# A change to a kernel

A Trainium2 kernel in raw Bass. Each change is traced through the code before it is run; then its result is given, and at the end why.

## The inputs

The reference program's inputs, by name, type and shape:

~~~text
x: float32 [4, 512, 512]
itok_BxS_13_99985: int32 [4, 512]
ctx_2048: float32 [4, 512, 512]
g_xattn: float32 [1]
g_ffn: float32 [1]
L0_ffn_weight: float32 [512, 512]
L0_ffn_bias: float32 [512]
~~~

## The kernel

This version passes the check below.

~~~python
import concourse.bass as bass
from concourse import mybir
from contextlib import ExitStack
def routed_swiglu_and_int8_ffn(nc, x, token_ids, ctx, g_xattn, g_ffn, ffn_weight, ffn_bias, out):
    f32, f16, bf16 = mybir.dt.float32, mybir.dt.float16, mybir.dt.bfloat16
    i32, i16 = mybir.dt.int32, mybir.dt.int16
    ALU, ACT, AX = mybir.AluOpType, mybir.ActivationFunctionType, mybir.AxisListType
    P = 128
    B, S, D = x.shape
    N = B * S
    E = ctx.shape[0]
    VOCAB = 25000
    PER_EXPERT = VOCAB // E
    C = N // P
    K = D // P
    NT = N // P + E - 1
    EPS = 1e-5
    QMAX = 127.0
    ROUND = 1.5 * 2.0 ** 23
    XN_SCALE = 2.0 ** 10
    UNITS = E * K
    x_rows = x.rearrange("b s d -> (b s) d")
    out_rows = out.rearrange("b s d -> (b s) d")
    es = ExitStack()
    with es:
        def sb(name, shape, dt):
            return es.enter_context(nc.sbuf_tensor(name, shape, dt))
        def sem(name):
            return es.enter_context(nc.semaphore(name))
        ids = sb("ids", [P, C], i32)
        ge = sb("ge", [P, E + 1, C], bf16)
        onehot = sb("onehot", [P, E, C], bf16)
        before = sb("before", [P, P], bf16)
        ones_bf = sb("ones_bf", [P, P], bf16)
        ones_f = sb("ones_f", [P, P], f32)
        ident = sb("ident", [P, P], f32)
        ident_bf = sb("ident_bf", [P, P], bf16)
        iota_lane = sb("iota_lane", [P, P], f32)
        iota_tile = sb("iota_tile", [P, NT], f32)
        token_no = sb("token_no", [P, C], f32)
        keep = sb("keep", [P, E, C], f32)
        counts = sb("counts", [P, 2, E, C], f32)
        upto = sb("upto", [P, E, C], f32)
        tiles_i = sb("tiles_i", [P, 2, E], i32)
        tiles_to = sb("tiles_to", [P, E], f32)
        first_tile = sb("first_tile", [P, E], f32)
        rank_a = sb("rank_a", [P, E, C], f32)
        rank_b = sb("rank_b", [P, E, C], f32)
        slot_f = sb("slot_f", [P, C], f32)
        slot = sb("slot", [P, C], i32)
        lane_i = sb("lane_i", [P, C], i32)
        tile_i = sb("tile_i", [P, C], i32)
        lane_hot = sb("lane_hot", [P, C, P], f16)
        tile_hot = sb("tile_hot", [P, C, NT], f32)
        tile_tok = sb("tile_tok", [P, C, NT], f16)
        past = sb("past", [P, E - 1, NT], f32)
        tile_expert = sb("tile_expert", [P, NT], i32)
        gather_row = sb("gather_row", [P, NT], i32)
        no_token = sb("no_token", [P, NT], f32)
        scatter_row = sb("scatter_row", [P, NT], i32)
        ctx_sb = sb("ctx_sb", [P, E, K, D], f32)
        ctx_sq = sb("ctx_sq", [P, K * D], bf16)
        row_norm = sb("row_norm", [P, E + 1], f32)
        norm_top = sb("norm_top", [P, 8], f32)
        pow2 = sb("pow2", [P, 8], f32)
        inv_w, w_scale, inv_h, a_scale, y_scale = (pow2[:, n:n + 1] for n in range(5))
        wt = sb("wt", [P, E * 2 * K * D], f16)
        gates = sb("gates", [P, 4], f32)
        half = sb("half", [P, 1], f32)
        half_silu = sb("half_silu", [P, 1], f32)
        ffn_sb = sb("ffn_sb", [P, K, D], f32)
        ffn_max = sb("ffn_max", [P, K], f32)
        ffn_step = sb("ffn_step", [P, K], f32)
        ffn_inv = sb("ffn_inv", [P, K], f32)
        ffn_round = sb("ffn_round", [P, K, D], f32)
        ffn_diag = sb("ffn_diag", [P, K, P], f32)
        ffn_t = sb("ffn_t", [P, K, D], bf16)
        step_row = sb("step_row", [P, D], f32)
        bias_in = sb("bias_in", [P, D], f32)
        bias_row = sb("bias_row", [P, D], f32)
        xg = sb("xg", [P, NT, D], f32)
        two = {}
        for name, dt in [("xn", f32), ("s", f32), ("a", f32), ("x1", f32), ("xc", f32), ("t", f32),
                         ("x1b", f32), ("yt", f32), ("o", f32), ("xcopy", f32), ("sq1_out", bf16), ("sq2_out", bf16),
                         ("xhi", f16), ("xlo", f16), ("ahi", f16), ("alo", f16), ("q", bf16)]:
            two[name] = [sb(f"{name}{b}", [P, D], dt) for b in range(2)]
        small = [sb(f"small{b}", [P, 14], f32) for b in range(2)]
        row_now = [sb(f"row_now{b}", [P, 1], i32) for b in range(2)]
        def col(b, n, w=1):
            return small[b][:, n:n + w]
        SUM1, NM1, SQ1, VE1, RS1, SUM2, NM2, SQ2, VE2, RS2, AMAX, XS, REC, RTOT = range(14)
        bank = {n: es.enter_context(nc.psum_tensor(f"ps_{n}", [P, D], f32))
                for n in ("xT", "h", "aT", "y", "q", "acc", "u0", "u1")}
        UNIT_BANKS = [bank[n] for n in ("h", "aT", "y", "u0", "u1")]
        ids_in, gates_in, ffn_in = sem("ids_in"), sem("gates_in"), sem("ffn_in")
        ctx_in = [sem(f"ctx_in{e}") for e in range(E)]
        consts = sem("consts")
        route = sem("route")
        tile_hot_done = sem("tile_hot_done")
        ranked, slotted = sem("ranked"), sem("slotted")
        tanh_done = sem("tanh_done")
        squared, squared_half = sem("squared"), sem("squared_half")
        norm, norm_pe = sem("norm"), sem("norm_pe")
        unit_t, unit_hi, unit_lo = sem("unit_t"), sem("unit_hi"), sem("unit_lo")
        ffn_maxed, ffn_stepped, ffn_inverse = sem("ffn_maxed"), sem("ffn_stepped"), sem("ffn_inverse")
        ffn_rounded, ffn_tr, ffn_ready = sem("ffn_rounded"), sem("ffn_tr"), sem("ffn_ready")
        bias_ready, step_row_ready = sem("bias_ready"), sem("step_row_ready")
        gathered_first = [sem(f"gathered{n}") for n in range(7)]
        gathered_rest = sem("gathered_rest")
        names = ("sum1 nm1 sq1 ve1 rs1 xn_ready xT_ready xhi_ready xlo_ready h_ready silu_ready a_ready "
                 "aT_ready ahi_ready alo_ready y_ready x1_ready nm2 xc_ready sq2 ve2 rs2 amax_ready "
                 "step_ready rec_ready rtot_ready t_ready tT_ready q_ready acc_ready yt_ready "
                 "x1b_ready o_ready row_ready")
        R = {n: sem(n) for n in names.split()}
        last_o_ready = sem("last_o_ready")
        scattered = [sem("scattered0"), sem("scattered1")]
        def after(eng, s, n):
            if not (isinstance(n, int) and n <= 0):
                eng.wait_ge(s, n)
        EARLY = len(gathered_first)
        LOOP0, LOOP1, LAST = 6, 16, NT + 5
        assert (LOOP1 - LOOP0) % 2 == 0 and LOOP1 + 2 <= NT
        def steps(eng, stages):
            for i in range(LOOP0):
                stages(i, i)
            with eng.Fori(0, (LOOP1 - LOOP0) // 2) as pair:
                for u in range(2):
                    stages(pair * 2 + (LOOP0 + u), LOOP0 + u)
            for i in range(LOOP1, LAST):
                stages(i, i)
        def exists(t):
            return not isinstance(t, int) or 0 <= t < NT
        block = es.enter_context(nc.Block())
        @block.sync
        def _(sp):
            sp.dma_start(ids[:, :], token_ids.rearrange("b s -> (b s)").rearrange("(p c) -> p c", c=C))\
              .then_inc(ids_in, 16)
            for e in range(E):
                sp.dma_start(ctx_sb[:, e, :, :], ctx[e, :, :].rearrange("(c p) j -> p c j", p=P))\
                  .then_inc(ctx_in[e], 16)
            sp.dma_start(ffn_sb[:, :, :], ffn_weight.rearrange("(c p) j -> p c j", p=P)).then_inc(ffn_in, 16)
            sp.dma_start(bias_in[:, :], ffn_bias.rearrange("(a d) -> a d", a=1).to_broadcast([P, D]))\
              .then_inc(ffn_in, 16)
        @block.gpsimd
        def _(gp):
            gp.memset(before[:, :], 1.0).then_inc(consts, 1)
            gp.memset(ident[:, :], 0.0).then_inc(consts, 1)
            gp.memset(keep[:, :, :], 1.0).then_inc(consts, 1)
            gp.memset(ones_bf[:, :], 1.0).then_inc(consts, 1)
            gp.iota(token_no[:, :], [[1, C]], base=1, channel_multiplier=C,
                    allow_small_or_imprecise_dtypes=True).then_inc(consts, 1)
            gp.wait_ge(consts, 3)
            gp.affine_select(out=before[:, :], in_=before[:, :], compare_op=ALU.is_gt, fill=0.0, base=0,
                             pattern=[[1, P]], channel_multiplier=-1).then_inc(consts, 1)
            gp.affine_select(out=keep[:, :, :], in_=keep[:, :, :], compare_op=ALU.not_equal, fill=0.0,
                             base=0, pattern=[[0, E], [1, C]], channel_multiplier=0).then_inc(consts, 1)
            gp.iota(iota_lane[:, :], [[1, P]], base=0, channel_multiplier=0,
                    allow_small_or_imprecise_dtypes=True).then_inc(consts, 1)
            gp.iota(iota_tile[:, :], [[1, NT]], base=0, channel_multiplier=0,
                    allow_small_or_imprecise_dtypes=True).then_inc(consts, 1)
            gp.affine_select(out=ident[:, :], in_=ident[:, :], compare_op=ALU.not_equal, fill=1.0, base=0,
                             pattern=[[-1, P]], channel_multiplier=1).then_inc(consts, 1)
            gp.memset(ones_f[:, :], 1.0).then_inc(consts, 1)
            gp.memset(half[:, :], -0.5).then_inc(consts, 1)
            gp.wait_ge(consts, 10)
            gp.tensor_copy(ident_bf[:, :], ident[:, :]).then_inc(consts, 1)
            def gather(t):
                s = gathered_first[t] if t < EARLY else gathered_rest
                gp.indirect_dma_start(xg[:, t, :], None, x_rows,
                                      bass.IndirectOffsetOnAxis(ap=gather_row[:, t:t + 1], axis=0))\
                  .then_inc(s, 16)
            def x_rstd(t, b):
                after(gp, R["ve1"], t + 1)
                gp.tensor_tensor(col(b, RS1), col(b, VE1), half[:, :], ALU.pow).then_inc(R["rs1"], 1)
            gp.wait_ge(consts, 12)
            gp.wait_ge(route, 16)
            for t in range(NT):
                gather(t)
                if t in (3, 5):
                    x_rstd((t - 3) // 2, (t - 3) // 2)
            def stages(i, ip):
                drained = isinstance(i, int) and i - 5 >= NT - 2
                if exists(i - 5) and not drained:
                    after(gp, R["o_ready"], i - 5 + 1)
                    after(gp, R["row_ready"], i - 5 + 1)
                t, b = i - 3, (ip - 3) % 2
                if exists(t):
                    if isinstance(t, int) and t == 0:
                        gp.wait_ge(bias_ready, 1)
                    after(gp, R["x1_ready"], t + 1)
                    gp.tensor_tensor(two["x1b"][b][:, :], two["x1"][b][:, :], bias_row[:, :], ALU.add)\
                      .then_inc(R["x1b_ready"], 1)
                if exists(i - 5):
                    rows = row_now[(ip - 5) % 2][:, :]
                    if drained:
                        gp.wait_ge(last_o_ready, i - 5 - (NT - 2) + 1)
                        rows = scatter_row[:, i - 5:i - 4]
                    gp.indirect_dma_start(out_rows, bass.IndirectOffsetOnAxis(ap=rows, axis=0),
                                          two["o"][(ip - 5) % 2][:, :], None, bounds_check=N - 1,
                                          oob_is_err=False).then_inc(scattered[(ip - 5) % 2], 16)
                t, b = i - 2, ip % 2
                if exists(t):
                    after(gp, R["ve2"], t + 1)
                    gp.tensor_tensor(col(b, RS2), col(b, VE2), half[:, :], ALU.pow).then_inc(R["rs2"], 1)
                t, b = i - 4, ip % 2
                if exists(t) and not (isinstance(t, int) and t >= NT - 2):
                    if isinstance(t, int) and t == 0:
                        gp.wait_ge(route, 18)
                    if not (isinstance(t, int) and t < 2):
                        gp.wait_ge(scattered[b], 8 * (t - b))
                    after(gp, R["yt_ready"], t + 1)
                    after(gp, R["x1b_ready"], t + 1)
                    gp.tensor_tensor(two["o"][b][:, :], two["yt"][b][:, :], two["x1b"][b][:, :], ALU.add)\
                      .then_inc(R["o_ready"], 1)
                    gp.tensor_copy(row_now[b][:, :], scatter_row[:, bass.ds(t, 1)]).then_inc(R["row_ready"], 1)
                t, b = i + 2, ip % 2
                if exists(t):
                    x_rstd(t, b)
            steps(gp, stages)
            gp.wait_ge(scattered[0], 16 * ((NT + 1) // 2))
            gp.wait_ge(scattered[1], 16 * (NT // 2))
        @block.scalar
        def _(act):
            act.dma_start(gates[:, 0:1], g_xattn.rearrange("(a n) -> a n", a=1).to_broadcast([P, 1]))\
               .then_inc(gates_in, 16)
            act.dma_start(gates[:, 1:2], g_ffn.rearrange("(a n) -> a n", a=1).to_broadcast([P, 1]))\
               .then_inc(gates_in, 16)
            act.wait_ge(gates_in, 32)
            act.activation(gates[:, 2:4], gates[:, 0:2], ACT.Tanh).then_inc(tanh_done, 1)
            def square_ctx(e, chunks):
                act.wait_ge(ctx_in[e], 16)
                after(act, squared, e)
                act.activation(ctx_sq[:, 0:chunks * D], ctx_sb[:, e, 0:chunks, :].rearrange("p c j -> p (c j)"),
                               ACT.Square, accum_out=row_norm[:, e:e + 1]).then_inc(squared, 1)
            def x_sum(t, b):
                if isinstance(t, int) and t < EARLY:
                    act.wait_ge(gathered_first[t], 16)
                elif isinstance(t, int) and t == EARLY:
                    act.wait_ge(gathered_rest, 16 * (NT - EARLY))
                act.activation(two["xcopy"][b][:, :], xg[:, bass.ds(t, 1), :].rearrange("p a d -> p (a d)"),
                               ACT.Copy, accum_out=col(b, SUM1)).then_inc(R["sum1"], 1)
            def x_square(t, b):
                after(act, R["nm1"], t + 1)
                act.activation(two["sq1_out"][b][:, :], two["xcopy"][b][:, :], ACT.Square, bias=col(b, NM1),
                               accum_out=col(b, SQ1)).then_inc(R["sq1"], 1)
            def x_high(t, b):
                after(act, R["xT_ready"], t + 1)
                after(act, R["h_ready"], t - 1)
                act.activation(two["xhi"][b][:, :], bank["xT"][:, :], ACT.Copy).then_inc(R["xhi_ready"], 1)
            for e in range(E - 1):
                square_ctx(e, K)
            x_sum(0, 0)
            x_square(0, 0)
            square_ctx(E - 1, K // 2)
            x_sum(1, 1)
            x_high(0, 0)
            x_square(1, 1)
            act.wait_ge(consts, 12)
            act.activation(half_silu[:, :], half[:, :], ACT.Silu)
            act.wait_ge(norm, 6)
            for n in range(UNITS):
                e, j = n // K, n % K
                act.wait_ge(unit_t, n + 1)
                o = ((e * 2 + 0) * K + j) * D
                act.activation(wt[:, o:o + D], UNIT_BANKS[n % len(UNIT_BANKS)][:, :], ACT.Copy,
                               scale=w_scale).then_inc(unit_hi, 1)
            act.wait_ge(norm, 9)
            def stages(i, ip):
                t, b = i + 2, ip % 2
                if exists(t):
                    x_sum(t, b)
                t, b = i - 2, ip % 2
                if exists(t):
                    after(act, R["nm2"], t + 1)
                    act.activation(two["xc"][b][:, :], two["x1"][b][:, :], ACT.Identity, bias=col(b, NM2))\
                       .then_inc(R["xc_ready"], 1)
                t, b = i, ip % 2
                if exists(t):
                    after(act, R["h_ready"], t + 1)
                    act.activation(two["s"][b][:, :], bank["h"][:, :], ACT.Silu, scale=inv_h)\
                       .then_inc(R["silu_ready"], 1)
                t, b = i + 1, (ip + 1) % 2
                if exists(t):
                    x_high(t, b)
                t, b = i - 2, ip % 2
                if exists(t):
                    after(act, R["xc_ready"], t + 1)
                    act.activation(two["sq2_out"][b][:, :], two["xc"][b][:, :], ACT.Square,
                                   accum_out=col(b, SQ2)).then_inc(R["sq2"], 1)
                t, b = i, ip % 2
                if exists(t):
                    after(act, R["aT_ready"], t + 1)
                    after(act, R["y_ready"], t - 1)
                    act.activation(two["ahi"][b][:, :], bank["aT"][:, :], ACT.Copy, scale=a_scale)\
                       .then_inc(R["ahi_ready"], 1)
                if isinstance(i, int) and i == 3:
                    for m in range(2):
                        act.wait_ge(ffn_tr, m + 1)
                        act.activation(ffn_t[:, 2 * m:2 * m + 2, :].rearrange("p c j -> p (c j)"),
                                       bank[("u0", "u1")[m]][:, :].bitcast(i16), ACT.Copy).then_inc(ffn_ready, 1)
                t, b = i - 3, (ip - 3) % 2
                if exists(t):
                    after(act, R["tT_ready"], t + 1)
                    after(act, R["acc_ready"], t - 1)
                    act.activation(two["q"][b][:, :], bank["q"][:, 0:D // 2].bitcast(i16), ACT.Copy)\
                       .then_inc(R["q_ready"], 1)
                t, b = i + 2, ip % 2
                if exists(t):
                    x_square(t, b)
            steps(act, stages)
        @block.tensor
        def _(pe):
            pe.wait_ge(consts, 6)
            pe.wait_ge(route, 2)
            acc = bank["acc"]
            hot = onehot[:, :, :].rearrange("p e c -> p (e c)")
            pe.matmul(acc[:, 0:E * C], before[:, :], hot, start=True, stop=True)
            pe.matmul(acc[:, E * C:2 * E * C], ones_bf[:, :], hot, start=True, stop=True).then_inc(ranked, 1)
            pe.wait_ge(consts, 10)
            def unit(n):
                e, j = n // K, n % K
                pe.wait_ge(ctx_in[e], 16)
                if n >= len(UNIT_BANKS):
                    pe.wait_ge(unit_lo, n - len(UNIT_BANKS) + 1)
                ps = UNIT_BANKS[n % len(UNIT_BANKS)]
                for c in range(K):
                    mm = pe.transpose(ps[:, c * P:(c + 1) * P], ctx_sb[:, e, c, j * P:(j + 1) * P], ident[:, :])
                mm.then_inc(unit_t, 1)
            for n in range(len(UNIT_BANKS)):
                unit(n)
            pe.wait_ge(route, 15)
            for c in range(C):
                mm = pe.matmul(acc[:, 256:256 + NT], lane_hot[:, c, :], tile_tok[:, c, :],
                               start=(c == 0), stop=(c == C - 1))
            mm.then_inc(slotted, 1)
            def turn(bank_out, src):
                for c in range(K):
                    mm = pe.transpose(bank_out[:, c * P:(c + 1) * P], src[:, c * P:(c + 1) * P], ident[:, :])
                return mm
            def turn_x(t, b):
                after(pe, R["xn_ready"], t + 1)
                after(pe, R["xlo_ready"], t)
                turn(bank["xT"], two["xn"][b]).then_inc(R["xT_ready"], 1)
            turn_x(0, 0)
            pe.wait_ge(norm, 1)
            pe.transpose(bank["q"][0:1, 0:P], norm_top[:, 0:1], ident[:, :]).then_inc(norm_pe, 1)
            pe.wait_ge(norm, 2)
            pe.wait_ge(consts, 12)
            pe.matmul(bank["q"][:, 256:257], ones_f[0:1, :], norm_top[0:1, 1:2], start=True, stop=True)\
              .then_inc(norm_pe, 1)
            for n in range(len(UNIT_BANKS), UNITS):
                unit(n)
            pe.wait_ge(route, 20)
            pe.wait_ge(unit_lo, UNITS)
            def product(bank_out, hi, lo, w0):
                for c in range(K):
                    w_hi, w_lo = (wt[:, bass.ds(w0 + (part * K + c) * D, D)] for part in range(2))
                    lhs_hi, lhs_lo = hi[:, c * P:(c + 1) * P], lo[:, c * P:(c + 1) * P]
                    pe.matmul(bank_out[:, :], lhs_hi, w_hi, start=(c == 0), stop=False)
                    pe.matmul(bank_out[:, :], lhs_lo, w_hi, start=False, stop=False)
                    mm = pe.matmul(bank_out[:, :], lhs_hi, w_lo, start=False, stop=(c == K - 1))
                return mm
            def expert_base(t):
                e = pe.value_load(tile_expert[0:1, bass.ds(t, 1)], min_val=0, max_val=E - 1)
                return e * (2 * K * D)
            def ffn_weight_turned():
                low = ffn_round[:, :, :].rearrange("p c j -> p (c j)").bitcast(bf16)\
                    .rearrange("p (c j two) -> p c j two", c=K, two=2)
                pe.wait_ge(ffn_rounded, K)
                for dc in range(K):
                    dst = bank[("u0", "u1")[dc // 2]][:, :].bitcast(bf16)
                    for oc in range(K):
                        at = ((dc % 2) * K + oc) * P
                        mm = pe.transpose(dst[:, at:at + P], low[:, oc, dc * P:(dc + 1) * P, 0], ident_bf[:, :])
                    if dc % 2:
                        mm.then_inc(ffn_tr, 1)
                pe.matmul(bank["acc"][:, :], ones_f[:, :], ffn_diag[:, :, :].rearrange("p c j -> p (c j)"),
                          start=True, stop=True).then_inc(ffn_tr, 1)
            def second_product(t, b, w0):
                after(pe, R["alo_ready"], t + 1)
                after(pe, R["x1_ready"], t)
                product(bank["y"], two["ahi"][b], two["alo"][b], w0).then_inc(R["y_ready"], 1)
            def stages(i, ip):
                w0 = expert_base(i) if exists(i) else None
                w0_before = expert_base(i - 1) if exists(i - 1) else None
                t, b = i, ip % 2
                if exists(t):
                    after(pe, R["xlo_ready"], t + 1)
                    after(pe, R["a_ready"], t)
                    product(bank["h"], two["xhi"][b], two["xlo"][b], w0).then_inc(R["h_ready"], 1)
                t, b = i + 1, (ip + 1) % 2
                if exists(t):
                    turn_x(t, b)
                if isinstance(i, int) and i == NT:
                    second_product(i - 1, (i - 1) % 2, w0_before)
                t, b = i - 4, ip % 2
                if exists(t):
                    if isinstance(t, int) and t == 0:
                        pe.wait_ge(ffn_ready, 2)
                        pe.wait_ge(step_row_ready, 1)
                    after(pe, R["q_ready"], t + 1)
                    after(pe, R["yt_ready"], t)
                    for c in range(K):
                        mm = pe.matmul(bank["acc"][:, :], two["q"][b][:, c * P:(c + 1) * P], ffn_t[:, c, :],
                                       start=(c == 0), stop=(c == K - 1))
                    mm.then_inc(R["acc_ready"], 1)
                t, b = i - 3, (ip - 3) % 2
                if exists(t):
                    after(pe, R["t_ready"], t + 1)
                    after(pe, R["q_ready"], t)
                    low = two["t"][b][:, :].bitcast(bf16).rearrange("p (j two) -> p j two", two=2)
                    dst = bank["q"][:, 0:D // 2].bitcast(bf16)
                    for c in range(K):
                        mm = pe.transpose(dst[:, c * P:(c + 1) * P], low[:, c * P:(c + 1) * P, 0], ident_bf[:, :])
                    mm.then_inc(R["tT_ready"], 1)
                t, b = i, ip % 2
                if exists(t):
                    after(pe, R["a_ready"], t + 1)
                    after(pe, R["alo_ready"], t)
                    turn(bank["aT"], two["a"][b]).then_inc(R["aT_ready"], 1)
                if isinstance(i, int) and i == 3:
                    ffn_weight_turned()
                t, b = i - 1, (ip - 1) % 2
                if exists(t) and not (isinstance(i, int) and i == NT):
                    second_product(t, b, w0_before)
            steps(pe, stages)
        @block.vector
        def _(dve):
            done = [0]
            def step_done(ins):
                done[0] += 1
                ins.then_inc(route, 1)
                dve.wait_ge(route, done[0])
            dve.memset(ge[:, 0, :], 1.0)
            dve.memset(ge[:, E, :], 0.0)
            dve.wait_ge(ids_in, 16)
            for e in range(1, E):
                last = dve.tensor_scalar(ge[:, e, :], ids[:, :], float(e * PER_EXPERT), None, ALU.is_ge)
            step_done(last)
            step_done(dve.tensor_tensor(onehot[:, :, :], ge[:, 0:E, :], ge[:, 1:E + 1, :], ALU.subtract))
            dve.wait_ge(ranked, 1)
            step_done(dve.tensor_copy(counts[:, :, :, :].rearrange("p a e c -> p (a e c)"),
                                      bank["acc"][:, 0:2 * E * C]))
            dve.wait_ge(consts, 7)
            step_done(dve.tensor_tensor_scan(upto[:, :, :].rearrange("p e c -> p (e c)"),
                                             keep[:, :, :].rearrange("p e c -> p (e c)"),
                                             counts[:, 1, :, :].rearrange("p e c -> p (e c)"),
                                             0.0, ALU.mult, ALU.add))
            step_done(dve.tensor_scalar(tiles_i[:, 0, :], upto[:, :, C - 1], float(P - 1), None, ALU.add))
            step_done(dve.tensor_scalar(tiles_i[:, 1, :], tiles_i[:, 0, :], 7, None,
                                        ALU.arith_shift_right))
            step_done(dve.tensor_tensor_scan(tiles_to[:, :], keep[:, 0, 1:1 + E], tiles_i[:, 1, :],
                                             0.0, ALU.mult, ALU.add))
            dve.tensor_tensor(first_tile[:, :], tiles_to[:, :], tiles_i[:, 1, :], ALU.subtract)
            step_done(dve.tensor_tensor(rank_a[:, :, :], upto[:, :, :], counts[:, 1, :, :], ALU.subtract))
            step_done(dve.tensor_tensor(rank_b[:, :, :], rank_a[:, :, :], counts[:, 0, :, :], ALU.add))
            step_done(dve.scalar_tensor_tensor(out=rank_a[:, :, :],
                                               in0=first_tile[:, :].unsqueeze(2).to_broadcast([P, E, C]),
                                               scalar=float(P), in1=rank_b[:, :, :],
                                               op0=ALU.mult, op1=ALU.add))
            step_done(dve.tensor_tensor(rank_b[:, :, :], rank_a[:, :, :], onehot[:, :, :], ALU.mult))
            step_done(dve.tensor_reduce(slot_f[:, :], rank_b[:, :, :].rearrange("p e c -> p c e"), AX.X, ALU.add))
            step_done(dve.tensor_copy(slot[:, :], slot_f[:, :]))
            dve.tensor_scalar(lane_i[:, :], slot[:, :], P - 1, None, ALU.bitwise_and)
            step_done(dve.tensor_scalar(tile_i[:, :], slot[:, :], 7, None, ALU.arith_shift_right))
            dve.wait_ge(consts, 9)
            dve.tensor_tensor(tile_hot[:, :, :], iota_tile[:, :].unsqueeze(1).to_broadcast([P, C, NT]),
                              tile_i[:, :].unsqueeze(2).to_broadcast([P, C, NT]), ALU.is_equal)\
               .then_inc(tile_hot_done, 1)
            dve.tensor_tensor(lane_hot[:, :, :], iota_lane[:, :].unsqueeze(1).to_broadcast([P, C, P]),
                              lane_i[:, :].unsqueeze(2).to_broadcast([P, C, P]), ALU.is_equal)
            dve.wait_ge(tile_hot_done, 1)
            step_done(dve.tensor_tensor(tile_tok[:, :, :], tile_hot[:, :, :],
                                        token_no[:, :].unsqueeze(2).to_broadcast([P, C, NT]), ALU.mult))
            dve.wait_ge(slotted, 1)
            slots = bank["acc"][:, 256:256 + NT]
            step_done(dve.tensor_scalar(gather_row[:, :], slots, 1.0, 0.0, ALU.subtract, ALU.max))
            step_done(dve.tensor_scalar(no_token[:, :], slots, 0.0, 2.0 * N, ALU.is_equal, ALU.mult))
            step_done(dve.scalar_tensor_tensor(out=scatter_row[:, :], in0=slots, scalar=1.0,
                                               in1=no_token[:, :], op0=ALU.subtract, op1=ALU.add))
            step_done(dve.tensor_tensor(past[:, :, :], iota_tile[:, :].unsqueeze(1).to_broadcast([P, E - 1, NT]),
                                        tiles_to[:, 0:E - 1].unsqueeze(2).to_broadcast([P, E - 1, NT]),
                                        ALU.is_ge))
            step_done(dve.tensor_reduce(no_token[:, :], past[:, :, :].rearrange("p e k -> p k e"), AX.X, ALU.add))
            step_done(dve.tensor_copy(tile_expert[:, :], no_token[:, :]))
            def row(t):
                return xg[:, bass.ds(t, 1), :].rearrange("p a d -> p (a d)")
            def first_residual(t, b):
                after(dve, R["y_ready"], t + 1)
                after(dve, R["x1b_ready"], t - 1)
                dve.scalar_tensor_tensor(out=two["x1"][b][:, :], in0=bank["y"][:, :], scalar=y_scale,
                                         in1=row(t), op0=ALU.mult, op1=ALU.add,
                                         accum_out=col(b, SUM2)).then_inc(R["x1_ready"], 1)
                after(dve, R["x1_ready"], t + 1)
                dve.tensor_scalar(col(b, NM2), col(b, SUM2), -1.0 / D, None, ALU.mult).then_inc(R["nm2"], 1)
            def x_mean(t, b):
                after(dve, R["sum1"], t + 1)
                dve.tensor_scalar(col(b, NM1), col(b, SUM1), -1.0 / D, None, ALU.mult).then_inc(R["nm1"], 1)
            def x_var(t, b):
                after(dve, R["sq1"], t + 1)
                dve.tensor_scalar(col(b, VE1), col(b, SQ1), 1.0 / (D * XN_SCALE ** 2), EPS / XN_SCALE ** 2,
                                  ALU.mult, ALU.add).then_inc(R["ve1"], 1)
            def x_norm(t, b):
                after(dve, R["rs1"], t + 1)
                after(dve, R["xT_ready"], t - 1)
                dve.tensor_scalar(two["xn"][b][:, :], row(t), col(b, NM1), col(b, RS1), ALU.add, ALU.mult)\
                   .then_inc(R["xn_ready"], 1)
            def x_low(t, b):
                after(dve, R["xhi_ready"], t + 1)
                dve.tensor_tensor(two["xlo"][b][:, :], bank["xT"][:, :], two["xhi"][b][:, :], ALU.subtract)\
                   .then_inc(R["xlo_ready"], 1)
            x_mean(0, 0)
            x_var(0, 0)
            dve.wait_ge(ctx_in[E - 1], 16)
            dve.scalar_tensor_tensor(out=ctx_sq[:, (K // 2) * D:],
                                     in0=ctx_sb[:, E - 1, K // 2:, :].rearrange("p c j -> p (c j)"), scalar=1.0,
                                     in1=ctx_sb[:, E - 1, K // 2:, :].rearrange("p c j -> p (c j)"),
                                     op0=ALU.mult, op1=ALU.mult,
                                     accum_out=row_norm[:, E:E + 1]).then_inc(squared_half, 1)
            x_norm(0, 0)
            x_mean(1, 1)
            dve.wait_ge(squared, E)
            dve.wait_ge(squared_half, 1)
            dve.tensor_reduce(norm_top[:, 0:1], row_norm[:, :], AX.X, ALU.max).then_inc(norm, 1)
            dve.wait_ge(norm_pe, 1)
            dve.tensor_reduce(norm_top[0:1, 1:2], bank["q"][0:1, 0:P], AX.X, ALU.max).then_inc(norm, 1)
            dve.wait_ge(norm_pe, 2)
            dve.tensor_scalar(norm_top[:, 2:3], bank["q"][:, 256:257], 1e-12, None, ALU.max).then_inc(norm, 1)
            dve.wait_ge(norm, 3)
            dve.tensor_scalar(pow2[:, 5:6].bitcast(i32), norm_top[:, 2:3].bitcast(i32), 24, 23,
                              ALU.logical_shift_right, ALU.logical_shift_left).then_inc(norm, 1)
            dve.wait_ge(norm, 4)
            dve.reciprocal(pow2[:, 6:7], pow2[:, 5:6]).then_inc(norm, 1)
            dve.wait_ge(norm, 5)
            dve.tensor_scalar(w_scale, pow2[:, 6:7], 2.0 ** (14 - 65), None, ALU.mult).then_inc(norm, 1)
            dve.wait_ge(norm, 6)
            x_low(0, 0)
            x_var(1, 1)
            dve.reciprocal(inv_w, w_scale).then_inc(norm, 1)
            dve.tensor_scalar(a_scale, w_scale, 2.0 ** -22 / XN_SCALE, None, ALU.mult).then_inc(norm, 1)
            dve.wait_ge(norm, 8)
            dve.tensor_scalar(inv_h, inv_w, 1.0 / XN_SCALE, None, ALU.mult).then_inc(norm, 1)
            dve.tensor_scalar(pow2[:, 7:8], inv_w, inv_w, 2.0 ** 22, ALU.mult, ALU.mult).then_inc(norm, 1)
            dve.wait_ge(norm, 10)
            dve.wait_ge(tanh_done, 1)
            dve.tensor_scalar(y_scale, pow2[:, 7:8], inv_w, gates[:, 2:3], ALU.mult, ALU.mult).then_inc(norm, 1)
            for n in range(UNITS):
                e, j = n // K, n % K
                dve.wait_ge(unit_hi, n + 1)
                hi, lo = (((e * 2 + part) * K + j) * D for part in range(2))
                dve.scalar_tensor_tensor(out=wt[:, lo:lo + D], in0=UNIT_BANKS[n % len(UNIT_BANKS)][:, :],
                                         scalar=w_scale, in1=wt[:, hi:hi + D],
                                         op0=ALU.mult, op1=ALU.subtract).then_inc(unit_lo, 1)
            def stages(i, ip):
                t, b = i + 1, (ip + 1) % 2
                if exists(t):
                    x_norm(t, b)
                t, b = i - 2, ip % 2
                if exists(t) and not (isinstance(t, int) and t == NT - 1):
                    first_residual(t, b)
                t, b = i + 2, ip % 2
                if exists(t):
                    x_mean(t, b)
                t, b = i - 2, ip % 2
                if exists(t):
                    after(dve, R["xc_ready"], t + 1)
                    dve.tensor_reduce(col(b, AMAX), two["xc"][b][:, :], AX.X, ALU.max,
                                      apply_absolute_value=True).then_inc(R["amax_ready"], 1)
                t, b = i, ip % 2
                if exists(t):
                    after(dve, R["silu_ready"], t + 1)
                    after(dve, R["aT_ready"], t - 1)
                    dve.tensor_tensor(two["a"][b][:, :], bank["h"][:, :], two["s"][b][:, :], ALU.mult)\
                       .then_inc(R["a_ready"], 1)
                t, b = i + 1, (ip + 1) % 2
                if exists(t):
                    x_low(t, b)
                t, b = i - 2, ip % 2
                if exists(t):
                    after(dve, R["sq2"], t + 1)
                    dve.tensor_scalar(col(b, VE2), col(b, SQ2), QMAX * QMAX / D, QMAX * QMAX * EPS,
                                      ALU.mult, ALU.add).then_inc(R["ve2"], 1)
                if isinstance(i, int) and i == NT:
                    first_residual(NT - 1, (NT - 1) % 2)
                if isinstance(i, int) and i < 2:
                    ffn_prepare(range(i * K // 2, (i + 1) * K // 2))
                t, b = i - 4, ip % 2
                if exists(t):
                    after(dve, R["acc_ready"], t + 1)
                    after(dve, R["o_ready"], t - 1)
                    dve.scalar_tensor_tensor(out=two["yt"][b][:, :], in0=bank["acc"][:, :], scalar=col(b, XS),
                                             in1=step_row[:, :], op0=ALU.mult, op1=ALU.mult)\
                       .then_inc(R["yt_ready"], 1)
                    if isinstance(t, int) and t >= NT - 2:
                        dve.wait_ge(R["yt_ready"], t + 1)
                        dve.wait_ge(R["x1b_ready"], t + 1)
                        dve.wait_ge(scattered[b], 8 * (t - b))
                        dve.tensor_tensor(two["o"][b][:, :], two["yt"][b][:, :], two["x1b"][b][:, :], ALU.add)\
                           .then_inc(last_o_ready, 1)
                if isinstance(i, int) and i == 3:
                    dve.wait_ge(ffn_tr, 3)
                    dve.tensor_scalar(step_row[:, :], bank["acc"][:, :], gates[:, 3:4], None, ALU.mult)\
                       .then_inc(step_row_ready, 1)
                t, b = i, ip % 2
                if exists(t):
                    after(dve, R["ahi_ready"], t + 1)
                    dve.scalar_tensor_tensor(out=two["alo"][b][:, :], in0=bank["aT"][:, :], scalar=a_scale,
                                             in1=two["ahi"][b][:, :], op0=ALU.mult, op1=ALU.subtract)\
                       .then_inc(R["alo_ready"], 1)
                t, b = i - 2, ip % 2
                if exists(t):
                    after(dve, R["rs2"], t + 1)
                    after(dve, R["amax_ready"], t + 1)
                    after(dve, R["yt_ready"], t - 1)
                    dve.tensor_scalar(col(b, XS), col(b, AMAX), col(b, RS2), 1e-12, ALU.mult, ALU.max)\
                       .then_inc(R["step_ready"], 1)
                t, b = i - 2, ip % 2
                if exists(t):
                    after(dve, R["step_ready"], t + 1)
                    dve.reciprocal(col(b, REC), col(b, XS)).then_inc(R["rec_ready"], 1)
                    after(dve, R["rec_ready"], t + 1)
                    dve.tensor_scalar(col(b, RTOT), col(b, REC), col(b, RS2), QMAX, ALU.mult, ALU.mult)\
                       .then_inc(R["rtot_ready"], 1)
                    after(dve, R["rtot_ready"], t + 1)
                    after(dve, R["tT_ready"], t - 1)
                    dve.tensor_scalar(two["t"][b][:, :], two["xc"][b][:, :], col(b, RTOT), ROUND,
                                      ALU.mult, ALU.add).then_inc(R["t_ready"], 1)
                t, b = i + 2, ip % 2
                if exists(t):
                    x_var(t, b)
            def ffn_prepare(chunks):
                dve.wait_ge(ffn_in, 32)
                for c in chunks:
                    dve.tensor_reduce(ffn_max[:, c:c + 1], ffn_sb[:, c, :], AX.X, ALU.max,
                                      apply_absolute_value=True).then_inc(ffn_maxed, 1)
                for c in chunks:
                    dve.wait_ge(ffn_maxed, c + 1)
                    dve.tensor_scalar(ffn_step[:, c:c + 1], ffn_max[:, c:c + 1], 1e-8, 1.0 / QMAX, ALU.max,
                                      ALU.mult).then_inc(ffn_stepped, 1)
                for c in chunks:
                    dve.wait_ge(ffn_stepped, c + 1)
                    dve.reciprocal(ffn_inv[:, c:c + 1], ffn_step[:, c:c + 1]).then_inc(ffn_inverse, 1)
                    dve.tensor_scalar(ffn_diag[:, c, :], ident[:, :], ffn_step[:, c:c + 1], None, ALU.mult)
                for c in chunks:
                    dve.wait_ge(ffn_inverse, c + 1)
                    dve.tensor_scalar(ffn_round[:, c, :], ffn_sb[:, c, :], ffn_inv[:, c:c + 1], ROUND,
                                      ALU.mult, ALU.add).then_inc(ffn_rounded, 1)
                if K - 1 in chunks:
                    dve.tensor_scalar(bias_row[:, :], bias_in[:, :], gates[:, 3:4], None, ALU.mult)\
                       .then_inc(bias_ready, 1)
            steps(dve, stages)
_INS = ['x', 'itok_BxS_13_99985', 'ctx_2048', 'g_xattn', 'g_ffn', 'L0_ffn_weight', 'L0_ffn_bias']
_OUTS = [((4, 512, 512), 'float32')]
def kernel(**inputs):
    import numpy as _np
    import concourse.bacc as _bacc
    from concourse import mybir as _mybir
    from concourse.bass_utils import run_bass_kernel_spmd as _run
    nc = _bacc.Bacc("TRN2", target_bir_lowering=False, num_devices=1)
    arrays, args = {}, []
    for name in _INS:
        a = _np.ascontiguousarray(inputs[name])
        arrays[f"in_{name}_dram"] = a
        args.append(nc.dram_tensor(f"in_{name}_dram", a.shape, _mybir.dt.from_np(a.dtype), kind="ExternalInput").ap())
    for i, (shape, dtype) in enumerate(_OUTS):
        dt = _mybir.dt.from_np(_np.dtype(dtype))
        args.append(nc.dram_tensor(f"out_{i}_dram", shape, dt, kind="ExternalOutput").ap())
    routed_swiglu_and_int8_ffn(nc, *args)
    r = _run(nc, [arrays], core_ids=[0])
    got = tuple(r.results[0][f"out_{i}_dram"] for i in range(len(_OUTS)))
    return got[0]
~~~

## The check

Each version is built for the chip and then run in the instruction-level simulator with its race detector on. The run must end, and the outputs must be finite and agree with the reference within bounds. A version can fail by a data race, a semaphore race, a deadlock, NaN or inf, wrong values, a read of memory that it has not written, or a refusal by the build. The simulator fills memory that was never written with NaN and refuses most reads of bytes that still belong to an earlier tile.

## Change 1, to the kernel above

~~~diff
--- before.py
+++ after.py
@@ -138,6 +138,7 @@
             for e in range(E):
                 sp.dma_start(ctx_sb[:, e, :, :], ctx[e, :, :].rearrange("(c p) j -> p c j", p=P))\
                   .then_inc(ctx_in[e], 16)
+            sp.wait_ge(gathered_first[2], 16)
             sp.dma_start(ffn_sb[:, :, :], ffn_weight.rearrange("(c p) j -> p c j", p=P)).then_inc(ffn_in, 16)
             sp.dma_start(bias_in[:, :], ffn_bias.rearrange("(a d) -> a d", a=1).to_broadcast([P, D]))\
               .then_inc(ffn_in, 16)
@@ -249,11 +250,10 @@
                 act.activation(two["xhi"][b][:, :], bank["xT"][:, :], ACT.Copy).then_inc(R["xhi_ready"], 1)
             for e in range(E - 1):
                 square_ctx(e, K)
+            square_ctx(E - 1, K // 2)
             x_sum(0, 0)
             x_square(0, 0)
-            square_ctx(E - 1, K // 2)
             x_sum(1, 1)
-            x_high(0, 0)
             x_square(1, 1)
             act.wait_ge(consts, 12)
             act.activation(half_silu[:, :], half[:, :], ACT.Silu)
@@ -262,6 +262,8 @@
                 e, j = n // K, n % K
                 act.wait_ge(unit_t, n + 1)
                 o = ((e * 2 + 0) * K + j) * D
+                if n == 2:
+                    x_high(0, 0)
                 act.activation(wt[:, o:o + D], UNIT_BANKS[n % len(UNIT_BANKS)][:, :], ACT.Copy,
                                scale=w_scale).then_inc(unit_hi, 1)
             act.wait_ge(norm, 9)
@@ -274,6 +276,11 @@
                     after(act, R["nm2"], t + 1)
                     act.activation(two["xc"][b][:, :], two["x1"][b][:, :], ACT.Identity, bias=col(b, NM2))\
                        .then_inc(R["xc_ready"], 1)
+                if isinstance(i, int) and i == 4:
+                    for m in range(2):
+                        act.wait_ge(ffn_tr, m + 1)
+                        act.activation(ffn_t[:, 2 * m:2 * m + 2, :].rearrange("p c j -> p (c j)"),
+                                       bank[("u0", "u1")[m]][:, :].bitcast(i16), ACT.Copy).then_inc(ffn_ready, 1)
                 t, b = i, ip % 2
                 if exists(t):
                     after(act, R["h_ready"], t + 1)
@@ -293,11 +300,6 @@
                     after(act, R["y_ready"], t - 1)
                     act.activation(two["ahi"][b][:, :], bank["aT"][:, :], ACT.Copy, scale=a_scale)\
                        .then_inc(R["ahi_ready"], 1)
-                if isinstance(i, int) and i == 3:
-                    for m in range(2):
-                        act.wait_ge(ffn_tr, m + 1)
-                        act.activation(ffn_t[:, 2 * m:2 * m + 2, :].rearrange("p c j -> p (c j)"),
-                                       bank[("u0", "u1")[m]][:, :].bitcast(i16), ACT.Copy).then_inc(ffn_ready, 1)
                 t, b = i - 3, (ip - 3) % 2
                 if exists(t):
                     after(act, R["tT_ready"], t + 1)
@@ -341,13 +343,13 @@
                 after(pe, R["xn_ready"], t + 1)
                 after(pe, R["xlo_ready"], t)
                 turn(bank["xT"], two["xn"][b]).then_inc(R["xT_ready"], 1)
-            turn_x(0, 0)
             pe.wait_ge(norm, 1)
             pe.transpose(bank["q"][0:1, 0:P], norm_top[:, 0:1], ident[:, :]).then_inc(norm_pe, 1)
             pe.wait_ge(norm, 2)
             pe.wait_ge(consts, 12)
             pe.matmul(bank["q"][:, 256:257], ones_f[0:1, :], norm_top[0:1, 1:2], start=True, stop=True)\
               .then_inc(norm_pe, 1)
+            turn_x(0, 0)
             for n in range(len(UNIT_BANKS), UNITS):
                 unit(n)
             pe.wait_ge(route, 20)
@@ -418,11 +420,11 @@
                     after(pe, R["a_ready"], t + 1)
                     after(pe, R["alo_ready"], t)
                     turn(bank["aT"], two["a"][b]).then_inc(R["aT_ready"], 1)
-                if isinstance(i, int) and i == 3:
-                    ffn_weight_turned()
                 t, b = i - 1, (ip - 1) % 2
                 if exists(t) and not (isinstance(i, int) and i == NT):
                     second_product(t, b, w0_before)
+                if isinstance(i, int) and i == 3:
+                    ffn_weight_turned()
             steps(pe, stages)
         @block.vector
         def _(dve):
@@ -509,19 +511,16 @@
                 after(dve, R["xhi_ready"], t + 1)
                 dve.tensor_tensor(two["xlo"][b][:, :], bank["xT"][:, :], two["xhi"][b][:, :], ALU.subtract)\
                    .then_inc(R["xlo_ready"], 1)
-            x_mean(0, 0)
-            x_var(0, 0)
             dve.wait_ge(ctx_in[E - 1], 16)
             dve.scalar_tensor_tensor(out=ctx_sq[:, (K // 2) * D:],
                                      in0=ctx_sb[:, E - 1, K // 2:, :].rearrange("p c j -> p (c j)"), scalar=1.0,
                                      in1=ctx_sb[:, E - 1, K // 2:, :].rearrange("p c j -> p (c j)"),
                                      op0=ALU.mult, op1=ALU.mult,
                                      accum_out=row_norm[:, E:E + 1]).then_inc(squared_half, 1)
-            x_norm(0, 0)
-            x_mean(1, 1)
             dve.wait_ge(squared, E)
             dve.wait_ge(squared_half, 1)
             dve.tensor_reduce(norm_top[:, 0:1], row_norm[:, :], AX.X, ALU.max).then_inc(norm, 1)
+            x_mean(0, 0)
             dve.wait_ge(norm_pe, 1)
             dve.tensor_reduce(norm_top[0:1, 1:2], bank["q"][0:1, 0:P], AX.X, ALU.max).then_inc(norm, 1)
             dve.wait_ge(norm_pe, 2)
@@ -534,8 +533,8 @@
             dve.wait_ge(norm, 5)
             dve.tensor_scalar(w_scale, pow2[:, 6:7], 2.0 ** (14 - 65), None, ALU.mult).then_inc(norm, 1)
             dve.wait_ge(norm, 6)
-            x_low(0, 0)
-            x_var(1, 1)
+            x_var(0, 0)
+            x_mean(1, 1)
             dve.reciprocal(inv_w, w_scale).then_inc(norm, 1)
             dve.tensor_scalar(a_scale, w_scale, 2.0 ** -22 / XN_SCALE, None, ALU.mult).then_inc(norm, 1)
             dve.wait_ge(norm, 8)
@@ -544,7 +543,11 @@
             dve.wait_ge(norm, 10)
             dve.wait_ge(tanh_done, 1)
             dve.tensor_scalar(y_scale, pow2[:, 7:8], inv_w, gates[:, 2:3], ALU.mult, ALU.mult).then_inc(norm, 1)
+            x_norm(0, 0)
+            x_var(1, 1)
             for n in range(UNITS):
+                if n == 3:
+                    x_low(0, 0)
                 e, j = n // K, n % K
                 dve.wait_ge(unit_hi, n + 1)
                 hi, lo = (((e * 2 + part) * K + j) * D for part in range(2))
@@ -558,6 +561,10 @@
                 t, b = i - 2, ip % 2
                 if exists(t) and not (isinstance(t, int) and t == NT - 1):
                     first_residual(t, b)
+                if isinstance(i, int) and i == 4:
+                    dve.wait_ge(ffn_tr, 3)
+                    dve.tensor_scalar(step_row[:, :], bank["acc"][:, :], gates[:, 3:4], None, ALU.mult)\
+                       .then_inc(step_row_ready, 1)
                 t, b = i + 2, ip % 2
                 if exists(t):
                     x_mean(t, b)
@@ -582,8 +589,8 @@
                                       ALU.mult, ALU.add).then_inc(R["ve2"], 1)
                 if isinstance(i, int) and i == NT:
                     first_residual(NT - 1, (NT - 1) % 2)
-                if isinstance(i, int) and i < 2:
-                    ffn_prepare(range(i * K // 2, (i + 1) * K // 2))
+                if isinstance(i, int) and i < K:
+                    ffn_prepare(i)
                 t, b = i - 4, ip % 2
                 if exists(t):
                     after(dve, R["acc_ready"], t + 1)
@@ -597,10 +604,6 @@
                         dve.wait_ge(scattered[b], 8 * (t - b))
                         dve.tensor_tensor(two["o"][b][:, :], two["yt"][b][:, :], two["x1b"][b][:, :], ALU.add)\
                            .then_inc(last_o_ready, 1)
-                if isinstance(i, int) and i == 3:
-                    dve.wait_ge(ffn_tr, 3)
-                    dve.tensor_scalar(step_row[:, :], bank["acc"][:, :], gates[:, 3:4], None, ALU.mult)\
-                       .then_inc(step_row_ready, 1)
                 t, b = i, ip % 2
                 if exists(t):
                     after(dve, R["ahi_ready"], t + 1)
@@ -628,24 +631,20 @@
                 t, b = i + 2, ip % 2
                 if exists(t):
                     x_var(t, b)
-            def ffn_prepare(chunks):
+            def ffn_prepare(c):
                 dve.wait_ge(ffn_in, 32)
-                for c in chunks:
-                    dve.tensor_reduce(ffn_max[:, c:c + 1], ffn_sb[:, c, :], AX.X, ALU.max,
-                                      apply_absolute_value=True).then_inc(ffn_maxed, 1)
-                for c in chunks:
-                    dve.wait_ge(ffn_maxed, c + 1)
-                    dve.tensor_scalar(ffn_step[:, c:c + 1], ffn_max[:, c:c + 1], 1e-8, 1.0 / QMAX, ALU.max,
-                                      ALU.mult).then_inc(ffn_stepped, 1)
-                for c in chunks:
-                    dve.wait_ge(ffn_stepped, c + 1)
-                    dve.reciprocal(ffn_inv[:, c:c + 1], ffn_step[:, c:c + 1]).then_inc(ffn_inverse, 1)
-                    dve.tensor_scalar(ffn_diag[:, c, :], ident[:, :], ffn_step[:, c:c + 1], None, ALU.mult)
-                for c in chunks:
-                    dve.wait_ge(ffn_inverse, c + 1)
-                    dve.tensor_scalar(ffn_round[:, c, :], ffn_sb[:, c, :], ffn_inv[:, c:c + 1], ROUND,
-                                      ALU.mult, ALU.add).then_inc(ffn_rounded, 1)
-                if K - 1 in chunks:
+                dve.tensor_reduce(ffn_max[:, c:c + 1], ffn_sb[:, c, :], AX.X, ALU.max,
+                                  apply_absolute_value=True).then_inc(ffn_maxed, 1)
+                dve.wait_ge(ffn_maxed, c + 1)
+                dve.tensor_scalar(ffn_step[:, c:c + 1], ffn_max[:, c:c + 1], 1e-8, 1.0 / QMAX, ALU.max,
+                                  ALU.mult).then_inc(ffn_stepped, 1)
+                dve.wait_ge(ffn_stepped, c + 1)
+                dve.reciprocal(ffn_inv[:, c:c + 1], ffn_step[:, c:c + 1]).then_inc(ffn_inverse, 1)
+                dve.tensor_scalar(ffn_diag[:, c, :], ident[:, :], ffn_step[:, c:c + 1], None, ALU.mult)
+                dve.wait_ge(ffn_inverse, c + 1)
+                dve.tensor_scalar(ffn_round[:, c, :], ffn_sb[:, c, :], ffn_inv[:, c:c + 1], ROUND,
+                                  ALU.mult, ALU.add).then_inc(ffn_rounded, 1)
+                if c == 0:
                     dve.tensor_scalar(bias_row[:, :], bias_in[:, :], gates[:, 3:4], None, ALU.mult)\
                        .then_inc(bias_ready, 1)
             steps(dve, stages)
~~~

### Trace

1. The hunks, in order.
- SP: adds `sp.wait_ge(gathered_first[2], 16)` before the `ffn_sb` and `bias_in` loads.
- ACT prologue: `square_ctx(E - 1, K // 2)` moves ahead of `x_sum(0, 0)`, and `x_high(0, 0)` leaves the prologue (`ctx_sq`, `row_norm`, `squared`).
- ACT unit loop: `x_high(0, 0)` is issued at n == 2 (bank xT, `xhi`).
- ACT stages: the `ffn_t` copies move from i == 3 to i == 4, after the `xc` step (banks u0, u1, `ffn_tr`, `ffn_ready`).
- PE prologue: `turn_x(0, 0)` moves after the two `norm_pe` instructions.
- PE stages: `ffn_weight_turned()` moves after `second_product` at i == 3 (u0, u1, acc).
- DVE prologue: `x_mean(0)`, `x_var(0)`, `x_norm(0)`, `x_mean(1)`, `x_low(0)`, `x_var(1)` all move later, so the `ctx_sq` half-square comes first.
- DVE stages: the `step_row` write moves to i == 4; `ffn_prepare(i)` handles one chunk at each of i = 0..3, and the bias row is made at c == 0.

2. SP wait: can it close a cycle? Gather 2 is issued by gpsimd after `gp.wait_ge(route, 16)`, before the first `x_rstd` at t == 3. Route 16 needs ids, `ranked`, `slotted` and consts. PE reaches `slotted` after units 0..4, which need `ctx_in`; those loads are issued on SP before the new wait. Nothing there needs `ffn_in`, so no cycle forms. `gathered_first[2]` gets one increment of 16, so its meaning is unambiguous.

3. ACT prologue against the DVE prologue, for deadlock. DVE reaches `dve.wait_ge(squared, E)`. ACT's E squares are now all issued before `x_sum(0, 0)` and wait only on `ctx_in` and `squared`, so this wait is met. `x_mean(0, 0)` then needs `sum1` 1, from ACT `x_sum(0, 0)`, which needs gather 0. `norm_pe` 1 and 2 come from PE after `norm` 1 and 2, with no wait on `xn_ready` in front of them any more.
After norm 6, `x_var(0, 0)` needs `sq1` 1; ACT `x_square(0, 0)` needs `nm1` 1, already given. `x_mean(1, 1)` needs `sum1` 2, then ACT `x_square(1, 1)` has `nm1` 2. `x_norm(0, 0)` needs `rs1` 1, from gpsimd after gather 3 and `ve1` 1. `x_var(1, 1)` has `sq1` 2. This prefix runs through.

4. Unit loops. PE `turn_x(0, 0)` needs `xn_ready` 1, issued by DVE before its unit loop. ACT does n = 0 and 1, then `x_high(0, 0)` on `xT_ready` 1, then n = 2. DVE handles n = 0, 1, 2 with `unit_hi` 1..3, then `x_low(0, 0)` with `xhi_ready` 1. PE unit 5 waits `unit_lo` 1. No wait points forward. The `ident` read by `turn_x` is covered by `pe.wait_ge(consts, 10)`.

5. What did the moved DVE block order? The removed waits in front of the half-square were `after(dve, R["sum1"], t + 1)` in `x_mean(0, 0)` and `after(dve, R["sq1"], t + 1)` in `x_var(0, 0)`. Those came from ACT instructions issued after `for e in range(E - 1): square_ctx(e, K)`. So before the change, reaching `sum1` 1 on ACT implied the earlier full squares were finished on that strictly FIFO engine.

6. Does the half-square touch memory those squares touch? ACT writes `ctx_sq[:, 0:chunks * D]` with chunks = K = D // P = 512 // 128 = 4, that is columns 0..2047, for e = 0..E-2. DVE writes `out=ctx_sq[:, (K // 2) * D:]`, columns 1024..2047. The two overlap in columns 1024..2047 on all 128 partitions. Only the last ACT square, with K // 2 chunks, stays in 0..1023. E is at least 2, since `past` is shaped `[P, E - 1, NT]`, so at least one full-width square exists.

7. Is there another order between them? In the new code DVE issues `dve.wait_ge(ctx_in[E - 1], 16)` and then writes. That semaphore reports the DMA for expert E-1, not ACT's work. The waits earlier on DVE are `ids_in`, `ranked`, `consts`, `route`, `tile_hot_done` and `slotted`. `ranked` and `slotted` come from PE, whose waits up to there are `consts`, `route` and `ctx_in`; units 0..4 skip the `unit_lo` wait because `n >= len(UNIT_BANKS)` is false. `consts` comes from gpsimd, which waits only on itself there. None descends from any ACT increment. `dve.wait_ge(squared, E)` stands after the write.

8. The reverse direction: does ACT wait for DVE before a full square? `square_ctx` waits `ctx_in[e]` and `squared` only, and before it ACT waits `gates_in`. So ACT squares 0..E-2 and the DVE half-square have no order either way. The overview page of the Trainium skill states that engines run in parallel and synchronise only through semaphores, and that unsynced concurrent access to the same memory is a hazard. This is a write-write race on `ctx_sq`. The bytes are scratch that nothing reads, so values survive; `row_norm` columns are distinct (e against E). The race detector looks at accesses, so the scratch nature does not excuse it.

9. Remaining places. FFN: DVE at i = 3 runs `ffn_prepare(3)` before anything needing `ffn_tr`; PE at the end of i = 3 waits `ffn_rounded` 4, and `second_product(2)` before it needs `alo_ready` 3 and `x1_ready` 2, from DVE i = 2 and early i = 3. ACT and DVE at i = 4 wait `ffn_tr` 2 and 3; to get there they need `y_ready` 3 from that `second_product`. PE at i = 4 waits `ffn_ready` 2 and `step_row_ready` before overwriting acc. No cycle.

10. `bias_row` at c == 0 follows `ffn_in` 32 and the earlier `tanh_done` wait; gpsimd reads it after `bias_ready` 1. `ffn_diag` chunk c is issued before `ffn_round` chunk c on the FIFO Vector queue, so `ffn_rounded` 4 covers it. Bank acc: the slot reads finish by `route` 20, and PE waits for that. These close.

11. Weighing: no deadlock, uninitialised read or wrong value was found. One fault stands: the unordered write of `ctx_sq[:, 1024:2048]` by DVE against ACT's full squares. It is unordered by construction whatever the timing. The forecast is a data race report.

Verdict before the run: it fails with a data race (chance of passing: 6 in 100).

### Result

The version failed with a data race.

~~~text
RaceCondition: Single-core race (core 0)
WRITE(ctx_sq) without proper synchronization with prior op WRITE(ctx_sq) which is Activation instruction #6, but this WRITE is only synchronized with Activation instructions through #0.
Prior Instruction I-350 : ACT Activation wait:S[squared]>=2 out=[dt.bfloat16@ctx_sq_set:[[2048, 128], [1, 2048]], dt.float32@row_norm_set+2:[[5, 128], [1, 1]]] in=[dt.float32@ctx_sb_set+4096:[[8192, 128], [1, 2048]], 0, 1, 0] func=ActivationFunctionType.Square  update:S[squared]++1
Current Instruction I-2691 : DVE TensorScalarPtr wait:S[ctx_in3]>=16 out=[dt.bfloat16@ctx_sq_set+1024:[[2048, 128], [1, 1024]], dt.float32@row_norm_set+4:[[5, 128], [1, 1]]] in=[dt.float32@ctx_sb_set+7168:[[8192, 128], [1, 1024]], 1, dt.float32@ctx_sb_set+7168:[[8192, 128], [1, 1024]]] op0=AluOpType.mult reverse0=False op1=AluOpType.mult reverse1=False apply_transpose=False is_tensor_scalar_addr=False is_scalar_tensor_tensor=True is_tensor_tensor_scan=False negate_second_output=False  update:S[squared_half]++1
~~~

## Trying a fix

Steps 5 to 8 found this race. I-350, waiting for `squared` 2, is the full-width square of expert 2; I-2691, waiting only on `ctx_in3`, is the Vector half-square at `ctx_sq` offset 1024. A wait for E - 1 squares restores the lost order.

~~~diff
--- before.py
+++ after.py
@@ -513,4 +513,5 @@
                    .then_inc(R["xlo_ready"], 1)
             dve.wait_ge(ctx_in[E - 1], 16)
+            dve.wait_ge(squared, E - 1)
             dve.scalar_tensor_tensor(out=ctx_sq[:, (K // 2) * D:],
                                      in0=ctx_sb[:, E - 1, K // 2:, :].rearrange("p c j -> p (c j)"), scalar=1.0,
~~~

Three increments cover exactly the three full squares; the fourth square stays in columns 0 to 1023. Its increment follows ACT's own wait for `squared` 3, so it is ordered after those counted. ACT's squares wait on nothing from Vector, so no cycle forms. The remaining risk is a hidden fault in the moved prologue, unit-loop or FFN blocks, but their waits recount cleanly. Chance of passing: 90 in 100.

The patched version passed the check.

The run confirms the restored order in the simulator; the patched version was not run on a chip. The patch cures the fault: each full square writes the shared columns, so E - 1 is the least count that covers them all. The half-square stays ahead of `x_mean(0, 0)` but can no longer overlap the full squares. A separate scratch buffer as its output would remove the conflict without that wait.

## Why change 1 failed

The rule, from the overview page of the Trainium skill, is that engines synchronise only through semaphores, so overlapping writes by two of them need an order. Before the change, the Vector waits for `sum1` and `sq1`, together with ScalarE's FIFO queue, supplied it. By the code nothing reads `ctx_sq` and the norms go to separate `row_norm` columns, so no output depends on the order of these writes; the checker objects to the unordered accesses themselves, and a chip was not run.

The trace in hindsight. The forecast of a data race was right, and by the real cause. Steps 5, 6 and 7 decided it: the order that the moved waits had carried, the exact overlap, and the absence of any other ACT increment reaching Vector first.

The SP wait, the moved prologue and unit-loop calls and the moved FFN work raised no fault in the simulator, since the patched version keeps those lines and adds only one Vector wait.

To carry over. When a wait-bearing call moves past a read or a write, list which earlier reads and writes of the other engine that wait also covered, by queue order or through other waits, and check shared scratch outputs as well as the data the call reads.
